# A change to a kernel

A Trainium2 kernel in Tile for eight cores. Each change is traced through the code before it is run; then its result is given, and at the end why.

## The kernel

This version passes the check below.

~~~python
import numpy as np
import ml_dtypes
import concourse.bass as bass
import concourse.tile as tile
from concourse import mybir
BF = mybir.dt.bfloat16
F32 = mybir.dt.float32
ACT = mybir.ActivationFunctionType
ALU = mybir.AluOpType
AX = mybir.AxisListType
NH, HD, RD, QR, KVR = 16, 128, 64, 192, 128
E, IM, ISH = 16, 352, 1408
EPS = 1e-5
ASCALE = 1.0 / float(np.sqrt(HD + RD))
def input_shard_spec():
    return {
        "L0_attn_x": (("core_a", "core_b"), None, None),
        "L0_c": (("core_a", "core_b"), None),
    }
def _slot_tiles(par):
    return [par, 1 - par, 3 - par, 2 + par]
def _tables():
    inv = 1.0 / 10000.0 ** (np.arange(0, RD, 2, dtype=np.float32) / RD)
    out = np.zeros((2, 128, 1792), np.float32)
    for par in range(2):
        tiles = _slot_tiles(par)
        pos = np.concatenate([np.arange(128) + 128 * t for t in tiles])
        fr = np.outer(inv, pos.astype(np.float32))
        out[par, :, 0:512] = np.tile(np.cos(fr), (4, 1))
        out[par, :, 512:1024] = np.tile(np.sin(fr), (4, 1))
        q0 = np.arange(128) + 128 * tiles[0]
        q1 = np.arange(128) + 128 * tiles[2]
        out[par, :, 1024:1280] = np.where(pos[None, :256] > q0[:, None], -1e30, 0.0)
        out[par, :, 1280:1792] = np.where(pos[None, :] > q1[:, None], -1e30, 0.0)
    return out.astype(ml_dtypes.bfloat16)
def _consts():
    a = np.zeros((128, 128 + 128 + 128 + 96), np.float32)
    a[:, 0:128] = np.eye(128)
    a[:, 128:256] = np.triu(np.ones((128, 128)))
    a[:, 256:384] = 1.0
    a[:, 384:480] = np.arange(96)[None, :]
    return a.astype(ml_dtypes.bfloat16)
NB = 8
def kernel(tc, ins, outs):
    nc = tc.nc
    PE = mybir.EngineType.PE
    x_d = ins["L0_attn_x"]
    out_d = outs[0]
    pid = nc.sync.partition_id()
    par = pid % 2
    cst_d = nc.inline_tensor(_consts(), name="cst_c")
    tab_d = nc.inline_tensor(_tables(), name="tab_c")
    def pool(name, bufs=1, side="left"):
        return tc.alloc_tile_pool(name=name, bufs=bufs, side=side)
    cp = pool("const")
    shp = pool("shw")
    atp = pool("attn")
    rot = pool("rot", bufs=2)
    stp = pool("start", side="right")
    srot = pool("srot", bufs=2, side="right")
    mm = nc.tensor.matmul
    cst = cp.tile([128, 480], BF, name="cst")
    ident, triu, ones, iota = cst[:, 0:128], cst[:, 128:256], cst[:, 256:384], cst[:, 384:480]
    c_sb = stp.tile([128, 4], BF, name="c_sb")
    x_sb = cp.tile([128, 4, 512], BF, name="x_sb")
    tabs = atp.tile([128, 1792], BF, name="tabs")
    nc.scalar.dma_start(c_sb[:], ins["L0_c"][0, :].rearrange("(p k) -> p k", k=4))
    nc.scalar.dma_start(cst[:], cst_d[:, :])
    offs = [par * 128, (1 - par) * 128, (3 - par) * 128, (2 + par) * 128]
    for s in range(4):
        nc.sync.dma_start(x_sb[:, s, :], x_d[0, bass.ds(offs[s], 128), :])
    wm = stp.tile([128, 4, 1024], BF, name="wm")
    wm2 = atp.tile([128, 4, 2048], BF, name="wm2")
    wmv = ins["L0_wmod"].rearrange("(p k) n -> p k n", k=4)
    nc.sync.dma_start(wm[:], wmv[:, :, 0:1024])
    wkvd = stp.tile([128, 4, 128], BF, name="wkvd")
    nc.sync.dma_start(wkvd[:], ins["L0_attn_wkv_down"].rearrange("(p k) n -> p k n", k=4))
    wkr = stp.tile([128, 4, 64], BF, name="wkr")
    nc.sync.dma_start(wkr[:], ins["L0_attn_wk_rope"].rearrange("(p k) n -> p k n", k=4))
    wqd0 = stp.tile([128, 4, 192], BF, name="wqd0")
    nc.sync.dma_start(wqd0[:], ins["L0_attn_wq_down"].rearrange("(p k) n -> p k n", k=4))
    nc.sync.dma_start(tabs[:], tab_d[bass.ds(par, 1), :, :].rearrange("o p n -> (o p) n"))
    wku = stp.tile([128, 2048], BF, name="wku")
    nc.sync.dma_start(wku[:], ins["L0_attn_wk_up"][:, :])
    wqr1 = stp.tile([128, 1024], BF, name="wqr1")
    wqr2 = stp.tile([128, 1024], BF, name="wqr2")
    nc.sync.dma_start(wqr1[:], ins["L0_attn_wq_rope"][0:128, :])
    nc.sync.dma_start(wqr2[0:64, :], ins["L0_attn_wq_rope"][128:192, :])
    nc.sync.dma_start(wqr2[64:128, :], ins["L0_attn_wq_rope"][128:192, :])
    wqu1 = stp.tile([128, 2048], BF, name="wqu1")
    wqu2 = stp.tile([128, 2048], BF, name="wqu2")
    nc.sync.dma_start(wqu1[:], ins["L0_attn_wq_up"][0:128, :])
    nc.sync.dma_start(wqu2[0:64, :], ins["L0_attn_wq_up"][128:192, :])
    nc.sync.dma_start(wqu2[64:128, :], ins["L0_attn_wq_up"][128:192, :])
    wvu = atp.tile([128, 2048], BF, name="wvu")
    nc.sync.dma_start(wvu[:], ins["L0_attn_wv_up"][:, :])
    wo = atp.tile([128, 16, 512], BF, name="wo")
    nc.sync.dma_start(wo[:], ins["L0_attn_wo"].rearrange("(h p) n -> p h n", p=128))
    nc.sync.dma_start(wm2[:], wmv[:, :, 1024:3072])
    rw = cp.tile([16, 512], BF, name="rw")
    nc.sync.dma_start(rw[:], ins["L0_ffn_router_w"][:, :])
    sgw = cp.tile([128, 4], BF, name="sgw")
    nc.sync.dma_start(sgw[:], ins["L0_ffn_sh_gate_w"].rearrange("(p k) o -> p (k o)", k=4))
    shg = shp.tile([128, 4, ISH], BF, name="shg")
    shu = shp.tile([128, 4, ISH], BF, name="shu")
    shd = shp.tile([128, 11, 512], BF, name="shd")
    nc.sync.dma_start(shg[:], ins["L0_ffn_sh_gate"].rearrange("(p k) n -> p k n", k=4))
    nc.sync.dma_start(shu[:], ins["L0_ffn_sh_up"].rearrange("(p k) n -> p k n", k=4))
    nc.sync.dma_start(shd[:], ins["L0_ffn_sh_down"].rearrange("(j p) n -> p j n", p=128))
    modT = cp.tile([128, 4, 4], F32, name="modT")
    ga_b = atp.tile([128, 512], F32, name="ga_b")
    gb_b = cp.tile([128, 512], F32, name="gb_b")
    x1 = cp.tile([128, 2, 512], F32, name="x1")
    h2n = cp.tile([128, 2, 512], BF, name="h2n")
    h2T = cp.tile([128, 4, 256], BF, name="h2T")
    st = cp.tile([128, 6, 6], F32, name="st")
    mv = cp.tile([128, 6, 2], F32, name="mv")
    rstd = cp.tile([128, 6], F32, name="rstd")
    mhalf = cp.tile([128, 4], F32, name="mhalf")
    nc.gpsimd.memset(mhalf[:], -0.5)
    rwT = cp.tile([128, 4, 17], BF, name="rwT")
    scb = cp.tile([128, 4, 128], BF, name="scb")
    sc = cp.tile([128, 4], BF, name="sc")
    def ln_rstd(i0, n):
        r = rstd[:, i0:i0 + n]
        nc.gpsimd.tensor_scalar(out=r, in0=mv[:, i0:i0 + n, 1], scalar1=EPS, scalar2=1.0, op0=ALU.add, op1=ALU.mult)
        nc.gpsimd.tensor_tensor(out=r, in0=r, in1=mhalf[:, 0:n], op=ALU.pow)
    pe_order = tc.manual_schedule(engines={PE})
    pe_order.__enter__()
    pa = tc.alloc_tile_pool(name="ps_a", bufs=1, space=bass.MemoryType.PSUM)
    scf = stp.tile([128, 4], F32, name="scf")
    nc.scalar.activation(scf[:], c_sb[:], ACT.Exp, scale=-1.0)
    nc.vector.tensor_scalar(out=scf[:], in0=scf[:], scalar1=1.0, scalar2=None, op0=ALU.add)
    nc.vector.reciprocal(scf[:], scf[:])
    nc.vector.tensor_tensor(out=sc[:], in0=c_sb[:], in1=scf[:], op=ALU.mult)
    for k in range(4):
        nc.gpsimd.tensor_copy(scb[:, k, :], sc[:, k:k + 1].to_broadcast([128, 128]))
    xn = stp.tile([128, 4, 512], BF, name="xn")
    hT = stp.tile([128, 4, 512], BF, name="hT")
    for s in range(4):
        nc.vector.bn_stats(st[:, s, :], x_sb[:, s, :])
        nc.vector.bn_aggr(mv[:, s, :], st[:, s, :])
    ln_rstd(0, 4)
    for s in range(4):
        nc.vector.tensor_scalar(out=xn[:, s, :], in0=x_sb[:, s, :], scalar1=mv[:, s, 0:1], scalar2=rstd[:, s:s + 1], op0=ALU.subtract, op1=ALU.mult)
    xnv = xn[:].rearrange("p s (h f) -> p s f h", f=4)
    def mod_cols(w, first):
        psm = pa.tile([128, 8], F32, name="psm", tag="b", bufs=2)
        wk = w.rearrange("p k (m h f) -> p k m f h", m=2, f=4)
        for mi in range(2):
            for f in range(4):
                for k in range(4):
                    mm(psm[:, mi * 4 + f:mi * 4 + f + 1], wk[:, k, mi, f, :], sc[:, k:k + 1], start=(k == 0), stop=(k == 3))
        nc.vector.tensor_copy(modT[:, first, :], psm[:, 0:4])
        nc.vector.tensor_scalar(out=modT[:, first + 1, :], in0=psm[:, 4:8], scalar1=1.0, scalar2=None, op0=ALU.add)
    mod_cols(wm[:], 0)
    for f in range(4):
        pst = pa.tile([128, 512], BF, name="pst", tag="a", bufs=2)
        for s in range(4):
            nc.tensor.transpose(pst[:, s * 128:(s + 1) * 128], xnv[:, s, f, :], ident)
        if f % 2 == 0:
            nc.vector.tensor_scalar(out=hT[:, f, :], in0=pst[:], scalar1=modT[:, 1, f:f + 1], scalar2=modT[:, 0, f:f + 1], op0=ALU.mult, op1=ALU.add)
        else:
            nc.scalar.activation(hT[:, f, :], pst[:], ACT.Identity, bias=modT[:, 0, f:f + 1], scale=modT[:, 1, f:f + 1])
    wkrA = stp.tile([128, 4, 2, 4, 32], BF, name="wkrA")
    for j in range(4):
        nc.gpsimd.tensor_copy(wkrA[:, :, :, j, :], wkr[:].rearrange("p k (two d) -> p k two d", two=2))
    wqd = stp.tile([128, 4, 128], BF, name="wqd")
    for j in range(2):
        nc.gpsimd.tensor_copy(wqd[:, :, j * 64:(j + 1) * 64], wqd0[:, :, 128:192])
    w1v = stp.tile([128, 4, 2, 128], BF, name="w1v")
    w2v = stp.tile([128, 4, 128], BF, name="w2v")
    for ab in range(2):
        nc.gpsimd.tensor_copy(w1v[:, :, ab, :].rearrange("p g (j d) -> p g j d", d=32),
                              wqr1[:].rearrange("p (g j two d) -> p two g j d", g=4, j=4, two=2)[:, ab, :, :, :])
        r = slice(64 * ab, 64 * ab + 64)
        nc.gpsimd.tensor_copy(w2v[r, :, :].rearrange("p g (j d) -> p g j d", d=32),
                              wqr2[r, :].rearrange("p (g j two d) -> p two g j d", g=4, j=4, two=2)[:, ab, :, :, :])
    cosT = tabs[:, 0:512]
    sinT = tabs[:, 512:1024]
    csq = stp.tile([128, 2, 2, 256], BF, name="csq")
    for ab in range(2):
        nc.gpsimd.tensor_copy(csq[:, 0, ab, :].rearrange("p (s t) -> p s t", s=2), cosT.rearrange("p (s t) -> p s t", s=4)[:, 0::2, :])
        nc.gpsimd.tensor_copy(csq[:, 1, ab, :].rearrange("p (s t) -> p s t", s=2), sinT.rearrange("p (s t) -> p s t", s=4)[:, 0::2, :])
    kvT = atp.tile([128, 512], BF, name="kvT")
    psk = pa.tile([128, 512], F32, name="psk", tag="b", bufs=2)
    for f in range(4):
        mm(psk[:], wkvd[:, f, :], hT[:, f, :], start=(f == 0), stop=(f == 3))
    nc.scalar.copy(kvT[:], psk[:])
    ql1 = stp.tile([128, 256], BF, name="ql1")
    ql2 = stp.tile([128, 256], BF, name="ql2")
    hown = hT[:].rearrange("p f (s t) -> p f s t", s=4)
    psq = pa.tile([128, 512], F32, name="psq", tag="b", bufs=2)
    for f in range(4):
        mm(psq[:, 0:256], wqd0[:, f, 0:128], hown[:, f, 0::2, :], start=(f == 0), stop=(f == 3))
    for f in range(4):
        mm(psq[:, 256:512], wqd[:, f, :], hown[:, f, 0::2, :], start=(f == 0), stop=(f == 3))
    nc.scalar.copy(ql1[:], psq[:, 0:256])
    nc.vector.tensor_copy(ql2[:], psq[:, 256:512])
    kr = atp.tile([128, 2, 512], BF, name="kr")
    kps = []
    for ab in range(2):
        p = pa.tile([128, 512], F32, name="psr", tag="pq", bufs=4)
        for f in range(4):
            mm(p[:], wkrA[:, f, ab, :, :].rearrange("p a b -> p (a b)"), hT[:, f, :], start=(f == 0), stop=(f == 3))
        kps.append(p)
    kt = stp.tile([128, 4, 512], BF, name="kt")
    for ab in range(2):
        nc.vector.tensor_tensor(out=kt[:, ab, :], in0=kps[ab][:], in1=cosT, op=ALU.mult)
        nc.vector.tensor_tensor(out=kt[:, 2 + ab, :], in0=kps[ab][:], in1=sinT, op=ALU.mult)
    nc.vector.tensor_tensor(out=kr[:, 0, :], in0=kt[:, 0, :], in1=kt[:, 3, :], op=ALU.subtract)
    nc.vector.tensor_tensor(out=kr[:, 1, :], in0=kt[:, 1, :], in1=kt[:, 2, :], op=ALU.add)
    kvt = atp.tile([128, 4, 128], BF, name="kvt")
    pst2 = pa.tile([128, 512], BF, name="pst2", tag="a", bufs=2)
    for s in range(4):
        nc.tensor.transpose(pst2[:, s * 128:(s + 1) * 128], kvT[:, s * 128:(s + 1) * 128], ident)
    nc.vector.tensor_copy(kvt[:].rearrange("p a b -> p (a b)"), pst2[:])
    wkT = stp.tile([128, 16, 128], BF, name="wkT")
    for g in range(4):
        pw = pa.tile([128, 512], BF, name="pw", tag="a", bufs=2)
        for j in range(4):
            h = 4 * g + j
            nc.tensor.transpose(pw[:, j * 128:(j + 1) * 128], wku[:, h * 128:(h + 1) * 128], ident)
        nc.scalar.copy(wkT[:, 4 * g:4 * g + 4, :].rearrange("p a b -> p (a b)"), pw[:])
    qr = atp.tile([128, 4, 2, 256], BF, name="qr")
    qabs = atp.tile([128, 16, 256], BF, name="qabs")
    for gp in range(2):
        pr = [pa.tile([128, 512], F32, name=f"pr{ab}", tag="pq", bufs=4) for ab in range(2)]
        for i in range(2):
            for ab in range(2):
                mm(pr[ab][:, i * 256:(i + 1) * 256], w1v[:, 2 * gp + i, ab, :], ql1[:], start=(i == 0), stop=False, skip_group_check=True)
        for i in range(2):
            for ab in range(2):
                r = slice(64 * ab, 64 * ab + 64)
                mm(pr[ab][:, i * 256:(i + 1) * 256], w2v[r, 2 * gp + i, :], ql2[r, :], start=False, stop=True, skip_group_check=True, tile_position=(64 * ab, 0))
        tq = srot.tile([128, 4, 512], BF, name="tq")
        for ab in range(2):
            for cs in range(2):
                nc.vector.tensor_tensor(out=tq[:, 2 * ab + cs, :], in0=pr[ab][:], in1=csq[:, cs, :, :].rearrange("p a b -> p (a b)"), op=ALU.mult)
        tv = tq[:].rearrange("p x (i t) -> p x i t", i=2)
        nc.gpsimd.tensor_tensor(out=qr[:, 2 * gp:2 * gp + 2, 0, :], in0=tv[:, 0, :, :], in1=tv[:, 3, :, :], op=ALU.subtract)
        nc.gpsimd.tensor_tensor(out=qr[:, 2 * gp:2 * gp + 2, 1, :], in0=tv[:, 2, :, :], in1=tv[:, 1, :, :], op=ALU.add)
    qcs = {}
    def q_content(g):
        pq = [pa.tile([128, 512], F32, name=f"pq{b}", tag="pq", bufs=4) for b in range(2)]
        for j in range(4):
            h = 4 * g + j
            mm(pq[j % 2][:, (j // 2) * 256:(j // 2 + 1) * 256], wqu1[:, h * 128:(h + 1) * 128], ql1[:], start=(j < 2), stop=False, skip_group_check=True)
        for j in range(4):
            h = 4 * g + j
            r = slice(64 * (j % 2), 64 * (j % 2) + 64)
            mm(pq[j % 2][:, (j // 2) * 256:(j // 2 + 1) * 256], wqu2[r, h * 128:(h + 1) * 128], ql2[r, :], start=False, stop=True, skip_group_check=True, tile_position=(64 * (j % 2), 0))
        qc = srot.tile([128, 2, 512], BF, name="qc")
        nc.scalar.copy(qc[:, 0, :], pq[0][:])
        nc.vector.tensor_copy(qc[:, 1, :], pq[1][:])
        qcs[g] = qc
    def q_absorb(g):
        for b in range(2):
            pq2 = pa.tile([128, 512], F32, name="pq2", tag="b", bufs=2)
            for i in range(2):
                mm(pq2[:, i * 256:(i + 1) * 256], wkT[:, 4 * g + 2 * i + b, :], qcs[g][:, b, i * 256:(i + 1) * 256], start=True, stop=True)
            o = qabs[:, 4 * g + b:4 * g + b + 3:2, :]
            i_ = pq2[:].rearrange("p (i t) -> p i t", i=2)
            if b == 0:
                nc.scalar.copy(o, i_)
            else:
                nc.vector.tensor_copy(o, i_)
    q_content(0)
    for g in range(1, 4):
        q_content(g)
        q_absorb(g - 1)
    q_absorb(3)
    pa.release()
    srot.release()
    stp.release()
    ewp = pool("expw", side="right")
    wgs = [ewp.tile([128, 4, IM], BF, name=f"wg{i}") for i in range(NB)]
    wus = [ewp.tile([128, 4, IM], BF, name=f"wu{i}") for i in range(NB)]
    wds = [ewp.tile([128, 3, 512], BF, name=f"wd{i}") for i in range(NB)]
    for i in range(NB):
        nc.gpsimd.memset(wds[i][0:16, 1:3, :], 0.0)
    def load_expert(e):
        i = e % NB
        nc.sync.dma_start(wgs[i][:], ins["L0_ffn_w_gate"][e].rearrange("(p k) n -> p k n", k=4))
        nc.sync.dma_start(wus[i][:], ins["L0_ffn_w_up"][e].rearrange("(p k) n -> p k n", k=4))
        nc.sync.dma_start(wds[i][:, 0, :], ins["L0_ffn_w_down"][e, 0:128, :])
        nc.sync.dma_start(wds[i][16:128, 1:3, :], ins["L0_ffn_w_down"][e, 128:352, :].rearrange("(j p) n -> p j n", p=112))
    for e in range(NB):
        load_expert(e)
    pb = tc.alloc_tile_pool(name="ps_b", bufs=1, space=bass.MemoryType.PSUM)
    groups = [(1, g) for g in range(4)] + [(0, g) for g in range(4)]
    T = {}
    WQ = {0: 256, 1: 512}
    def s_main(i, j):
        qt, g = groups[i]
        W = WQ[qt]
        if j == 0:
            T["S", i] = [pb.tile([128, 512], F32, name=f"S{jj}", tag=f"S{jj}", bufs=1) for jj in range(4)]
        mm(T["S", i][j][:, 0:W], qabs[:, 4 * g + j, qt * 128:(qt + 1) * 128], kvT[:, 0:W], start=True, stop=False)
    def s_rope(i):
        qt, g = groups[i]
        W = WQ[qt]
        for ab in range(2):
            for j in range(4):
                r = slice(32 * j, 32 * j + 32)
                mm(T["S", i][j][:, 0:W], qr[r, g, ab, qt * 128:(qt + 1) * 128], kr[r, ab, 0:W], start=False, stop=(ab == 1), tile_position=(32 * j, 0))
        mask = tabs[:, 1024:1280] if qt == 0 else tabs[:, 1280:1792]
        nmax = rot.tile([128, 4], F32, name="nmax")
        rs = rot.tile([128, 4], F32, name="rs")
        rr = rot.tile([128, 4], F32, name="rr")
        T["P", i] = []
        T["D", i] = []
        for j in range(4):
            sm = rot.tile([128, 512], F32, name="sm", bufs=3)
            nc.vector.tensor_tensor_reduce(out=sm[:, 0:W], in0=T["S", i][j][:, 0:W], in1=mask, scale=-ASCALE, scalar=1e30, op0=ALU.add, op1=ALU.min, accum_out=nmax[:, j:j + 1])
            pr_ = rot.tile([128, 512], BF, name="pr_", bufs=5)
            nc.scalar.activation(pr_[:, 0:W], sm[:, 0:W], ACT.Exp, bias=nmax[:, j:j + 1], scale=-1.0, accum_out=rs[:, j:j + 1])
            nc.vector.reciprocal(rr[:, j:j + 1], rs[:, j:j + 1])
            dg = rot.tile([128, 128], BF, name="dg", bufs=5)
            nc.gpsimd.tensor_scalar(out=dg[:], in0=ident, scalar1=rr[:, j:j + 1], scalar2=1.0, op0=ALU.mult, op1=ALU.mult)
            T["P", i].append(pr_)
            T["D", i].append(dg)
    def p_trans(i, j):
        qt, g = groups[i]
        W = WQ[qt]
        nk = W // 128
        if j == 0:
            T["PT", i] = rot.tile([128, 4, 4, 128], BF, name="PT")
        pt = pb.tile([128, 512], F32, name="pt", tag="pt", bufs=2)
        for t in range(nk):
            mm(pt[:, t * 128:(t + 1) * 128], T["P", i][j][:, t * 128:(t + 1) * 128], T["D", i][j][:], start=True, stop=True)
        eng = nc.scalar.copy if j == 1 else nc.vector.tensor_copy
        eng(T["PT", i][:, 0:nk, j, :], pt[:, 0:W].rearrange("p (t q) -> p t q", q=128))
    def av(i):
        qt, g = groups[i]
        nk = WQ[qt] // 128
        pol = pb.tile([128, 512], F32, name="pol", tag="pol", bufs=1)
        for t in range(nk):
            mm(pol[:], kvt[:, t, :], T["PT", i][:, t, :, :].rearrange("p a b -> p (a b)"), start=(t == 0), stop=(t == nk - 1))
        ol = rot.tile([128, 512], BF, name="ol")
        nc.scalar.copy(ol[:], pol[:])
        T["ol", i] = ol
    def vup(i):
        qt, g = groups[i]
        poh = pb.tile([128, 512], F32, name="poh", tag="pol", bufs=1)
        for j in range(4):
            mm(poh[:, j * 128:(j + 1) * 128], wvu[:, (4 * g + j) * 128:(4 * g + j + 1) * 128], T["ol", i][:, j * 128:(j + 1) * 128], start=True, stop=True)
        oh = rot.tile([128, 512], BF, name="oh")
        nc.scalar.copy(oh[:], poh[:])
        T["oh", i] = oh
    def wout(i):
        qt, g = groups[i]
        if g == 0:
            T["pso"] = pb.tile([128, 512], F32, name="pso", tag="pso", bufs=1)
        for j in range(4):
            mm(T["pso"][:], T["oh", i][:, j * 128:(j + 1) * 128], wo[:, 4 * g + j, :], start=(g == 0 and j == 0), stop=(g == 3 and j == 3))
        if g == 3:
            t1 = rot.tile([128, 512], F32, name="t1", bufs=1)
            nc.vector.tensor_tensor(out=t1[:], in0=T["pso"][:], in1=ga_b[:], op=ALU.mult)
            nc.vector.tensor_tensor(out=x1[:, qt, :], in0=t1[:], in1=x_sb[:, 2 * qt, :], op=ALU.add)
            nc.vector.bn_stats(st[:, 4 + qt, :], x1[:, qt, :])
            nc.vector.bn_aggr(mv[:, 4 + qt, :], st[:, 4 + qt, :])
            ln_rstd(4 + qt, 1)
            nc.vector.tensor_scalar(out=h2n[:, qt, :], in0=x1[:, qt, :], scalar1=mv[:, 4 + qt, 0:1], scalar2=rstd[:, 4 + qt:5 + qt], op0=ALU.subtract, op1=ALU.mult)
    h2v = h2n[:].rearrange("p s (h f) -> p s f h", f=4)
    def h2_trans(pl, s, tag, bufs):
        pst = pl.tile([128, 4, 128], BF, name="pst3", tag=tag, bufs=bufs)
        for f in range(4):
            nc.tensor.transpose(pst[:, f, :], h2v[:, s, f, :], ident)
        for f in range(4):
            o = h2T[:, f, s * 128:(s + 1) * 128]
            if f % 2 == 0:
                nc.vector.tensor_scalar(out=o, in0=pst[:, f, :], scalar1=modT[:, 3, f:f + 1], scalar2=modT[:, 2, f:f + 1], op0=ALU.mult, op1=ALU.add)
            else:
                nc.scalar.activation(o, pst[:, f, :], ACT.Identity, bias=modT[:, 2, f:f + 1], scale=modT[:, 3, f:f + 1])
    def gate_bcast(off, gt):
        psg = pb.tile([128, 512], F32, name="psg", tag="pt", bufs=2)
        for k in range(4):
            mm(psg[:], scb[:, k, :], wm2[:, k, off:off + 512], start=(k == 0), stop=(k == 3))
        sgn = rot.tile([128, 512], F32, name="sgn", bufs=1)
        nc.scalar.activation(gt[:], psg[:], ACT.Abs, scale=2.0)
        nc.vector.tensor_scalar(out=sgn[:], in0=psg[:], scalar1=0.0, scalar2=0.5, op0=ALU.is_ge, op1=ALU.subtract)
        nc.vector.scalar_tensor_tensor(out=gt[:], in0=gt[:], scalar=0.5, in1=sgn[:], op0=ALU.max, op1=ALU.mult)
    def mod2():
        psm = pb.tile([128, 8], F32, name="psm2", tag="pt", bufs=2)
        wk = wm2[:, :, 512:1536].rearrange("p k (m h f) -> p k m f h", m=2, f=4)
        for mi in range(2):
            for f in range(4):
                for k in range(4):
                    mm(psm[:, mi * 4 + f:mi * 4 + f + 1], wk[:, k, mi, f, :], sc[:, k:k + 1], start=(k == 0), stop=(k == 3))
        nc.vector.tensor_copy(modT[:, 2, :], psm[:, 0:4])
        nc.vector.tensor_scalar(out=modT[:, 3, :], in0=psm[:, 4:8], scalar1=1.0, scalar2=None, op0=ALU.add)
        prw = pb.tile([128, 4, 16], BF, name="prw", tag="pt", bufs=2)
        for f in range(4):
            nc.tensor.transpose(prw[:, f, :], rw[:].rearrange("e (h f) -> e f h", f=4)[:, f, :], ident[0:16, 0:16])
        nc.vector.tensor_copy(rwT[:, :, 0:16], prw[:])
        nc.vector.tensor_copy(rwT[:, :, 16:17], sgw[:].rearrange("p (k o) -> p k o", o=1))
    NG = len(groups)
    for j in range(4):
        s_main(0, j)
    s_rope(0)
    for i in range(NG):
        for j in range(4):
            if i + 1 < NG:
                s_main(i + 1, j)
            p_trans(i, j)
        if i >= 1:
            vup(i - 1)
        if i + 1 < NG:
            s_rope(i + 1)
        if i == 2:
            gate_bcast(0, ga_b)
        if i == 3:
            gate_bcast(1536, gb_b)
        if i >= 1:
            wout(i - 1)
        av(i)
        if i == 4:
            mod2()
        if i == 6:
            h2_trans(pb, 1, "pt", 2)
    vup(NG - 1)
    wout(NG - 1)
    pb.release()
    rot.release()
    atp.release()
    fp = pool("ffn")
    fr = pool("ffnr", bufs=2)
    pf = tc.alloc_tile_pool(name="ps_f", bufs=1, space=bass.MemoryType.PSUM)
    ash = fp.tile([128, 11, 256], BF, name="ash")
    def shared_up(s):
        for j in range(11):
            pg = pf.tile([128, 2, 128], F32, name="pgs", tag="g", bufs=2)
            for w, W in enumerate((shg, shu)):
                for f in range(4):
                    mm(pg[:, w, :], W[:, f, j * 128:(j + 1) * 128], h2T[:, f, s * 128:(s + 1) * 128], start=(f == 0), stop=(f == 3))
            sl = fr.tile([128, 128], BF, name="sls", bufs=3)
            nc.scalar.activation(sl[:], pg[:, 0, :], ACT.Silu)
            nc.vector.tensor_tensor(out=ash[:, j, s * 128:(s + 1) * 128], in0=pg[:, 1, :], in1=sl[:], op=ALU.mult)
    shared_up(1)
    h2_trans(pf, 0, "y", 2)
    plg = pf.tile([128, 2, 17], F32, name="plg", tag="y", bufs=2)
    for s in range(2):
        for f in range(4):
            mm(plg[:, s, :], h2T[:, f, s * 128:(s + 1) * 128], rwT[:, f, :], start=(f == 0), stop=(f == 3))
    lg = fp.tile([128, 2, 17], F32, name="lg")
    m8 = fp.tile([128, 2, 8], F32, name="m8")
    dl = fp.tile([128, 2, 16], F32, name="dl")
    ex = fp.tile([128, 2, 16], F32, name="ex")
    exs = fp.tile([128, 2], F32, name="exs")
    mk = fp.tile([128, 2, 16], BF, name="mk")
    pm = fp.tile([128, 2, 16], F32, name="pm")
    s4 = fp.tile([128, 2], F32, name="s4")
    comb = fp.tile([128, 2, 16], F32, name="comb")
    sg = fp.tile([128, 2], F32, name="sg")
    posm = fp.tile([128, 2, 16], F32, name="posm")
    econ = fp.tile([128, 32], F32, name="econ")
    nc.gpsimd.memset(econ[:], float(np.e))
    nc.vector.tensor_copy(lg[:], plg[:])
    for s in range(2):
        nc.vector.max(m8[:, s, :], lg[:, s, 0:16])
        nc.vector.tensor_scalar(out=mk[:, s, :], in0=lg[:, s, 0:16], scalar1=m8[:, s, 3:4], scalar2=None, op0=ALU.is_ge)
    for s in range(2):
        nc.vector.tensor_scalar(out=dl[:, s, :], in0=lg[:, s, 0:16], scalar1=m8[:, s, 0:1], scalar2=None, op0=ALU.subtract)
    nc.gpsimd.tensor_tensor(out=ex[:].rearrange("p a b -> p (a b)"), in0=econ[:], in1=dl[:].rearrange("p a b -> p (a b)"), op=ALU.pow)
    pcs = pf.tile([128, 2, 16], F32, name="pcs", tag="y", bufs=2)
    mm(pcs[:, 0, :], triu, mk[:, 0, :], start=True, stop=True)
    mm(pcs[:, 1, :], ones, mk[:, 0, :], start=True, stop=False)
    mm(pcs[:, 1, :], triu, mk[:, 1, :], start=False, stop=True)
    nc.vector.tensor_tensor(out=posm[:], in0=pcs[:], in1=mk[:], op=ALU.mult)
    nc.vector.tensor_scalar(out=posm[:], in0=posm[:], scalar1=-1.0, scalar2=None, op0=ALU.add)
    S = fp.tile([128, 2, 3, 16, 32], BF, name="S")
    Sw = fp.tile([128, 2, 3, 16, 32], BF, name="Sw")
    iob = iota.rearrange("p (i o r) -> p i o r", i=3, o=1).to_broadcast([128, 3, 16, 32])
    for s in range(2):
        nc.vector.tensor_tensor(out=S[:, s, :, :, :], in0=iob, in1=posm[:, s, :].rearrange("p (o e q) -> p o e q", o=1, q=1).to_broadcast([128, 3, 16, 32]), op=ALU.is_equal)
    nc.vector.reduce_sum(exs[:], ex[:], axis=AX.X)
    nc.vector.reciprocal(exs[:], exs[:])
    for s in range(2):
        nc.vector.scalar_tensor_tensor(out=pm[:, s, :], in0=ex[:, s, :], scalar=exs[:, s:s + 1], in1=mk[:, s, :], op0=ALU.mult, op1=ALU.mult, accum_out=s4[:, s:s + 1])
    nc.vector.tensor_scalar(out=s4[:], in0=s4[:], scalar1=1e-9, scalar2=None, op0=ALU.max)
    nc.vector.reciprocal(s4[:], s4[:])
    for s in range(2):
        nc.vector.tensor_scalar(out=comb[:, s, :], in0=pm[:, s, :], scalar1=s4[:, s:s + 1], scalar2=None, op0=ALU.mult)
    nc.scalar.activation(sg[:], lg[:, :, 16], ACT.Tanh, scale=0.5)
    nc.vector.tensor_scalar(out=sg[:], in0=sg[:], scalar1=1.0, scalar2=0.5, op0=ALU.add, op1=ALU.mult)
    for s in range(2):
        nc.gpsimd.tensor_tensor(out=Sw[:, s, :, :, :], in0=S[:, s, :, :, :], in1=comb[:, s, :].rearrange("p (o e q) -> p o e q", o=1, q=1).to_broadcast([128, 3, 16, 32]), op=ALU.mult)
    shared_up(0)
    acc = fp.tile([128, 2, 512], F32, name="acc")
    for s in range(2):
        py = pf.tile([128, 512], F32, name="py", tag="y", bufs=2)
        for j in range(11):
            mm(py[:], ash[:, j, s * 128:(s + 1) * 128], shd[:, j, :], start=(j == 0), stop=(j == 10))
        nc.vector.scalar_tensor_tensor(out=acc[:, s, :], in0=py[:], scalar=sg[:, s:s + 1], in1=gb_b[:], op0=ALU.mult, op1=ALU.mult)
        nc.gpsimd.tensor_tensor(out=acc[:, s, :], in0=acc[:, s, :], in1=x1[:, s, :], op=ALU.add)
    hs = fp.tile([128, 4, 3, 16, 32], BF, name="hs")
    for i in range(3):
        for f in range(4):
            pgt = pf.tile([128, 512], F32, name="pgt", tag="u", bufs=2)
            for s in range(2):
                mm(pgt[:], h2v[:, s, f, :], S[:, s, i, :, :].rearrange("p a b -> p (a b)"), start=(s == 0), stop=(s == 1))
            o = hs[:, f, i, :, :].rearrange("p a b -> p (a b)")
            if f % 2 == 0:
                nc.vector.tensor_scalar(out=o, in0=pgt[:], scalar1=modT[:, 3, f:f + 1], scalar2=modT[:, 2, f:f + 1], op0=ALU.mult, op1=ALU.add)
            else:
                nc.scalar.activation(o, pgt[:], ACT.Identity, bias=modT[:, 2, f:f + 1], scale=modT[:, 3, f:f + 1])
    STt = fp.tile([128, 12, 2, 128], BF, name="STt")
    for i in range(3):
        pstw = pf.tile([128, 4, 2, 128], BF, name="pstw", tag="y", bufs=2)
        for qd in range(4):
            for s in range(2):
                nc.tensor.transpose(pstw[:, qd, s, :], Sw[:, s, i, 4 * qd:4 * qd + 4, :].rearrange("p a b -> p (a b)"), ident)
        if i == 1:
            nc.scalar.copy(STt[:, i::3, :, :], pstw[:])
        else:
            nc.vector.tensor_copy(STt[:, i::3, :, :], pstw[:])
    pacc = [pf.tile([128, 512], F32, name=f"pacc{s}", tag=f"acc{s}", bufs=1) for s in range(2)]
    ae = {}
    def expert_up(e):
        i = e % NB
        pg = pf.tile([128, 3, 96], F32, name="pg", tag="g", bufs=2)
        pu = pf.tile([128, 3, 96], F32, name="pu", tag="u", bufs=2)
        for p_, W in ((pg, wgs[i]), (pu, wus[i])):
            for j, c0 in enumerate((0, 112, 224)):
                for f in range(4):
                    mm(p_[:, j, :], W[:, f, c0:c0 + 128], hs[:, f, :, e, :], start=(f == 0), stop=(f == 3))
        sl = fr.tile([128, 3, 96], BF, name="sle", bufs=3)
        nc.scalar.activation(sl[:], pg[:], ACT.Silu)
        a = fr.tile([128, 3, 96], BF, name="ae", bufs=8)
        nc.vector.tensor_tensor(out=a[:], in0=pu[:], in1=sl[:], op=ALU.mult)
        ae[e] = a
    ys = {}
    def quad_down(qd):
        for i in range(3):
            py = pf.tile([128, 512], F32, name="pyq", tag="y", bufs=2)
            for j in range(3):
                for q in range(4):
                    e = 4 * qd + q
                    mm(py[32 * q:32 * q + 32, :], ae[e][:, j, 32 * i:32 * i + 32], wds[e % NB][:, j, :], start=(j == 0), stop=(j == 2), tile_position=(0, 32 * q))
            y = fr.tile([128, 512], BF, name="y", bufs=7)
            if i == 1:
                nc.vector.tensor_copy(y[:], py[:])
            else:
                nc.scalar.copy(y[:], py[:])
            ys[qd, i] = y
        for q in range(4):
            if 4 * qd + q + NB < E:
                load_expert(4 * qd + q + NB)
    def quad_scatter(qd):
        for s in range(2):
            for i in range(3):
                mm(pacc[s][:], STt[:, 3 * qd + i, s, :], ys[qd, i][:], start=(qd == 0 and i == 0), stop=(qd == 3 and i == 2))
    for e in range(E):
        expert_up(e)
        if e % 4 == 0 and e >= 4:
            quad_down(e // 4 - 1)
        if e % 4 == 1 and e >= 5:
            quad_scatter(e // 4 - 1)
    quad_down(3)
    quad_scatter(3)
    pe_order.__exit__(None, None, None)
    fin = fp.tile([128, 2, 512], BF, name="fin")
    every = fp.tile([128, 2, 8, 512], BF, name="every")
    with tc.collective(replica_groups=[list(range(8))], shared_outs=[every[:]], sems=2) as cc:
        for s in range(2):
            tmp = fr.tile([128, 512], F32, name="tmp")
            nc.vector.tensor_tensor(out=tmp[:], in0=pacc[s][:], in1=gb_b[:], op=ALU.mult)
            nc.vector.tensor_tensor(out=fin[:, s, :], in0=tmp[:], in1=acc[:, s, :], op=ALU.add)
            cc.remote_dma_broadcast_einops(every[:, s, :, :], fin[:, s, :], remote_sem=cc.sems[s], repeat="R p f -> S p R f")
        for s in range(2):
            cc.wait_inc(cc.sems[s], 16, acquire=[every[:, s, :, :]])
            for r in range(8):
                b, pr2 = r // 2, r % 2
                t = _slot_tiles(pr2)[2 * s]
                nc.sync.dma_start(out_d[b, t * 128:(t + 1) * 128, :], every[:, s, r, :])
    pf.release()
    fr.release()
    fp.release()
    ewp.release()
    shp.release()
    cp.release()
~~~

## The check

Each version is built for the chip and then run in the instruction-level simulator with its race detector on. The run must end, and the outputs must be finite and agree with the reference within bounds. A version can fail by a data race, a semaphore race, a deadlock, NaN or inf, wrong values, a read of memory that it has not written, or a refusal by the build. The simulator fills memory that was never written with NaN and refuses most reads of bytes that still belong to an earlier tile. Tile gives a tile its slot at its first write; tiles of one tag take their slots in the order in which the code first writes them, while other ready work may be reordered; a deadlock over slots is found when the kernel is built. The race detector takes semaphore waits and drains, with what follows from them, as order. Queue order serves between TensorE's matmuls and transposes, except in the row-tile case below; on another engine it does not order a compute instruction's write after an earlier compute instruction's read, whatever the distance. It also counts as data races, when nothing orders them, two engines on one PSUM bank and 32-partition quadrant, reads included; two matmuls from different row tiles of one tiling mode into one bank and quadrant; and two Pool instructions in which different Q7 cores both read or both write the same 16 partitions, the cores being counted from each operand's start partition. A wait on an engine's compute instruction covers its earlier compute instructions. Most reads of SBUF or PSUM bytes last written under another tensor's name are refused, padding included.

## Change 1, to the kernel above

~~~diff
--- before.py
+++ after.py
@@ -3,6 +3,8 @@
 import concourse.bass as bass
 import concourse.tile as tile
 from concourse import mybir
+from concourse.libnrt import CoreAddress, get_dma_mask_from_physical
+from concourse.replica_groups import logical_to_physical_core_id
 BF = mybir.dt.bfloat16
 F32 = mybir.dt.float32
 ACT = mybir.ActivationFunctionType
@@ -40,7 +42,7 @@
     a[:, 256:384] = 1.0
     a[:, 384:480] = np.arange(96)[None, :]
     return a.astype(ml_dtypes.bfloat16)
-NB = 8
+NB = 11
 def kernel(tc, ins, outs):
     nc = tc.nc
     PE = mybir.EngineType.PE
@@ -101,12 +103,12 @@
     nc.sync.dma_start(rw[:], ins["L0_ffn_router_w"][:, :])
     sgw = cp.tile([128, 4], BF, name="sgw")
     nc.sync.dma_start(sgw[:], ins["L0_ffn_sh_gate_w"].rearrange("(p k) o -> p (k o)", k=4))
-    shg = shp.tile([128, 4, ISH], BF, name="shg")
-    shu = shp.tile([128, 4, ISH], BF, name="shu")
-    shd = shp.tile([128, 11, 512], BF, name="shd")
-    nc.sync.dma_start(shg[:], ins["L0_ffn_sh_gate"].rearrange("(p k) n -> p k n", k=4))
-    nc.sync.dma_start(shu[:], ins["L0_ffn_sh_up"].rearrange("(p k) n -> p k n", k=4))
-    nc.sync.dma_start(shd[:], ins["L0_ffn_sh_down"].rearrange("(j p) n -> p j n", p=128))
+    shg = shp.tile([128, 5632], BF, name="shg", tag="sh0", bufs=1)[:].rearrange("p (k n) -> p k n", k=4)
+    shu = shp.tile([128, 5632], BF, name="shu", tag="sh1", bufs=1)[:].rearrange("p (k n) -> p k n", k=4)
+    shd = shp.tile([128, 5632], BF, name="shd", tag="sh2", bufs=1)[:].rearrange("p (j n) -> p j n", j=11)
+    nc.sync.dma_start(shg, ins["L0_ffn_sh_gate"].rearrange("(p k) n -> p k n", k=4))
+    nc.sync.dma_start(shu, ins["L0_ffn_sh_up"].rearrange("(p k) n -> p k n", k=4))
+    nc.sync.dma_start(shd, ins["L0_ffn_sh_down"].rearrange("(j p) n -> p j n", p=128))
     modT = cp.tile([128, 4, 4], F32, name="modT")
     ga_b = atp.tile([128, 512], F32, name="ga_b")
     gb_b = cp.tile([128, 512], F32, name="gb_b")
@@ -274,19 +276,21 @@
     srot.release()
     stp.release()
     ewp = pool("expw", side="right")
-    wgs = [ewp.tile([128, 4, IM], BF, name=f"wg{i}") for i in range(NB)]
-    wus = [ewp.tile([128, 4, IM], BF, name=f"wu{i}") for i in range(NB)]
-    wds = [ewp.tile([128, 3, 512], BF, name=f"wd{i}") for i in range(NB)]
-    for i in range(NB):
-        nc.gpsimd.memset(wds[i][0:16, 1:3, :], 0.0)
-    def load_expert(e):
-        i = e % NB
-        nc.sync.dma_start(wgs[i][:], ins["L0_ffn_w_gate"][e].rearrange("(p k) n -> p k n", k=4))
-        nc.sync.dma_start(wus[i][:], ins["L0_ffn_w_up"][e].rearrange("(p k) n -> p k n", k=4))
-        nc.sync.dma_start(wds[i][:, 0, :], ins["L0_ffn_w_down"][e, 0:128, :])
-        nc.sync.dma_start(wds[i][16:128, 1:3, :], ins["L0_ffn_w_down"][e, 128:352, :].rearrange("(j p) n -> p j n", p=112))
+    ew = {}
+    def load_up(e):
+        t = ewp.tile([128, 2 * 1536], BF, name=f"ew{e}", tag=f"ew{e % NB}", bufs=1)
+        nc.gpsimd.memset(t[:, 2816:2848], 0.0)
+        nc.sync.dma_start(t[:, 0:1408].rearrange("p (k n) -> p k n", k=4), ins["L0_ffn_w_gate"][e].rearrange("(p k) n -> p k n", k=4))
+        nc.sync.dma_start(t[:, 1408:2816].rearrange("p (k n) -> p k n", k=4), ins["L0_ffn_w_up"][e].rearrange("(p k) n -> p k n", k=4))
+        ew[e] = t
+    wd = {}
+    def load_down(e, t):
+        v = t.rearrange("p (j n) -> p j n", j=3)
+        nc.sync.dma_start(v[:, 0:2, :], ins["L0_ffn_w_down"][e, 0:256, :].rearrange("(j p) n -> p j n", p=128))
+        nc.sync.dma_start(v[0:96, 2, :], ins["L0_ffn_w_down"][e, 256:352, :])
+        wd[e] = v
     for e in range(NB):
-        load_expert(e)
+        load_up(e)
     pb = tc.alloc_tile_pool(name="ps_b", bufs=1, space=bass.MemoryType.PSUM)
     groups = [(1, g) for g in range(4)] + [(0, g) for g in range(4)]
     T = {}
@@ -427,22 +431,18 @@
     fp = pool("ffn")
     fr = pool("ffnr", bufs=2)
     pf = tc.alloc_tile_pool(name="ps_f", bufs=1, space=bass.MemoryType.PSUM)
+    every = fp.tile([128, 8, 2, 2, 256], BF, name="every")
     ash = fp.tile([128, 11, 256], BF, name="ash")
-    def shared_up(s):
-        for j in range(11):
-            pg = pf.tile([128, 2, 128], F32, name="pgs", tag="g", bufs=2)
-            for w, W in enumerate((shg, shu)):
-                for f in range(4):
-                    mm(pg[:, w, :], W[:, f, j * 128:(j + 1) * 128], h2T[:, f, s * 128:(s + 1) * 128], start=(f == 0), stop=(f == 3))
-            sl = fr.tile([128, 128], BF, name="sls", bufs=3)
-            nc.scalar.activation(sl[:], pg[:, 0, :], ACT.Silu)
-            nc.vector.tensor_tensor(out=ash[:, j, s * 128:(s + 1) * 128], in0=pg[:, 1, :], in1=sl[:], op=ALU.mult)
-    shared_up(1)
-    h2_trans(pf, 0, "y", 2)
-    plg = pf.tile([128, 2, 17], F32, name="plg", tag="y", bufs=2)
-    for s in range(2):
-        for f in range(4):
-            mm(plg[:, s, :], h2T[:, f, s * 128:(s + 1) * 128], rwT[:, f, :], start=(f == 0), stop=(f == 3))
+    def bank(shape, dt, name):
+        return pf.tile(shape, dt, name=name, tag="b", bufs=6)
+    def shared_up(s, j):
+        pg = bank([128, 2, 128], F32, "pgs")
+        for w, W in enumerate((shg, shu)):
+            for f in range(4):
+                mm(pg[:, w, :], W[:, f, j * 128:(j + 1) * 128], h2T[:, f, s * 128:(s + 1) * 128], start=(f == 0), stop=(f == 3))
+        sl = fr.tile([128, 128], BF, name="sls", bufs=3)
+        nc.scalar.activation(sl[:], pg[:, 0, :], ACT.Silu)
+        nc.vector.tensor_tensor(out=ash[:, j, s * 128:(s + 1) * 128], in0=pg[:, 1, :], in1=sl[:], op=ALU.mult)
     lg = fp.tile([128, 2, 17], F32, name="lg")
     m8 = fp.tile([128, 2, 8], F32, name="m8")
     dl = fp.tile([128, 2, 16], F32, name="dl")
@@ -451,53 +451,81 @@
     mk = fp.tile([128, 2, 16], BF, name="mk")
     pm = fp.tile([128, 2, 16], F32, name="pm")
     s4 = fp.tile([128, 2], F32, name="s4")
-    comb = fp.tile([128, 2, 16], F32, name="comb")
+    comb = fp.tile([128, 2, 16], BF, name="comb")
     sg = fp.tile([128, 2], F32, name="sg")
-    posm = fp.tile([128, 2, 16], F32, name="posm")
+    posm = fp.tile([128, 2, 16], BF, name="posm")
     econ = fp.tile([128, 32], F32, name="econ")
-    nc.gpsimd.memset(econ[:], float(np.e))
-    nc.vector.tensor_copy(lg[:], plg[:])
-    for s in range(2):
-        nc.vector.max(m8[:, s, :], lg[:, s, 0:16])
-        nc.vector.tensor_scalar(out=mk[:, s, :], in0=lg[:, s, 0:16], scalar1=m8[:, s, 3:4], scalar2=None, op0=ALU.is_ge)
-    for s in range(2):
-        nc.vector.tensor_scalar(out=dl[:, s, :], in0=lg[:, s, 0:16], scalar1=m8[:, s, 0:1], scalar2=None, op0=ALU.subtract)
-    nc.gpsimd.tensor_tensor(out=ex[:].rearrange("p a b -> p (a b)"), in0=econ[:], in1=dl[:].rearrange("p a b -> p (a b)"), op=ALU.pow)
-    pcs = pf.tile([128, 2, 16], F32, name="pcs", tag="y", bufs=2)
-    mm(pcs[:, 0, :], triu, mk[:, 0, :], start=True, stop=True)
-    mm(pcs[:, 1, :], ones, mk[:, 0, :], start=True, stop=False)
-    mm(pcs[:, 1, :], triu, mk[:, 1, :], start=False, stop=True)
-    nc.vector.tensor_tensor(out=posm[:], in0=pcs[:], in1=mk[:], op=ALU.mult)
-    nc.vector.tensor_scalar(out=posm[:], in0=posm[:], scalar1=-1.0, scalar2=None, op0=ALU.add)
     S = fp.tile([128, 2, 3, 16, 32], BF, name="S")
     Sw = fp.tile([128, 2, 3, 16, 32], BF, name="Sw")
-    iob = iota.rearrange("p (i o r) -> p i o r", i=3, o=1).to_broadcast([128, 3, 16, 32])
-    for s in range(2):
-        nc.vector.tensor_tensor(out=S[:, s, :, :, :], in0=iob, in1=posm[:, s, :].rearrange("p (o e q) -> p o e q", o=1, q=1).to_broadcast([128, 3, 16, 32]), op=ALU.is_equal)
-    nc.vector.reduce_sum(exs[:], ex[:], axis=AX.X)
-    nc.vector.reciprocal(exs[:], exs[:])
-    for s in range(2):
-        nc.vector.scalar_tensor_tensor(out=pm[:, s, :], in0=ex[:, s, :], scalar=exs[:, s:s + 1], in1=mk[:, s, :], op0=ALU.mult, op1=ALU.mult, accum_out=s4[:, s:s + 1])
-    nc.vector.tensor_scalar(out=s4[:], in0=s4[:], scalar1=1e-9, scalar2=None, op0=ALU.max)
-    nc.vector.reciprocal(s4[:], s4[:])
-    for s in range(2):
-        nc.vector.tensor_scalar(out=comb[:, s, :], in0=pm[:, s, :], scalar1=s4[:, s:s + 1], scalar2=None, op0=ALU.mult)
-    nc.scalar.activation(sg[:], lg[:, :, 16], ACT.Tanh, scale=0.5)
-    nc.vector.tensor_scalar(out=sg[:], in0=sg[:], scalar1=1.0, scalar2=0.5, op0=ALU.add, op1=ALU.mult)
-    for s in range(2):
-        nc.gpsimd.tensor_tensor(out=Sw[:, s, :, :, :], in0=S[:, s, :, :, :], in1=comb[:, s, :].rearrange("p (o e q) -> p o e q", o=1, q=1).to_broadcast([128, 3, 16, 32]), op=ALU.mult)
-    shared_up(0)
+    nc.gpsimd.memset(econ[:], float(np.e))
+    def route_logits():
+        plg = bank([128, 2, 17], F32, "plg")
+        for s in range(2):
+            for f in range(4):
+                mm(plg[:, s, :], h2T[:, f, s * 128:(s + 1) * 128], rwT[:, f, :], start=(f == 0), stop=(f == 3))
+        nc.vector.tensor_copy(lg[:], plg[:])
+        for s in range(2):
+            nc.vector.max(m8[:, s, :], lg[:, s, 0:16])
+            nc.vector.tensor_scalar(out=mk[:, s, :], in0=lg[:, s, 0:16], scalar1=m8[:, s, 3:4], scalar2=None, op0=ALU.is_ge)
+        for s in range(2):
+            nc.vector.tensor_scalar(out=dl[:, s, :], in0=lg[:, s, 0:16], scalar1=m8[:, s, 0:1], scalar2=None, op0=ALU.subtract)
+        nc.gpsimd.tensor_tensor(out=ex[:].rearrange("p a b -> p (a b)"), in0=econ[:], in1=dl[:].rearrange("p a b -> p (a b)"), op=ALU.pow)
+    def route_pos():
+        pcs = bank([128, 2, 16], F32, "pcs")
+        mm(pcs[:, 0, :], triu, mk[:, 0, :], start=True, stop=True)
+        mm(pcs[:, 1, :], ones, mk[:, 0, :], start=True, stop=False)
+        mm(pcs[:, 1, :], triu, mk[:, 1, :], start=False, stop=True)
+        nc.vector.tensor_tensor(out=posm[:], in0=pcs[:], in1=mk[:], op=ALU.mult)
+        nc.vector.tensor_scalar(out=posm[:], in0=posm[:], scalar1=-1.0, scalar2=None, op0=ALU.add)
+    def route_weights():
+        nc.vector.reduce_sum(exs[:], ex[:], axis=AX.X)
+        nc.vector.reciprocal(exs[:], exs[:])
+        for s in range(2):
+            nc.vector.scalar_tensor_tensor(out=pm[:, s, :], in0=ex[:, s, :], scalar=exs[:, s:s + 1], in1=mk[:, s, :], op0=ALU.mult, op1=ALU.mult, accum_out=s4[:, s:s + 1])
+        nc.vector.tensor_scalar(out=s4[:], in0=s4[:], scalar1=1e-9, scalar2=None, op0=ALU.max)
+        nc.vector.reciprocal(s4[:], s4[:])
+        for s in range(2):
+            nc.vector.tensor_scalar(out=comb[:, s, :], in0=pm[:, s, :], scalar1=s4[:, s:s + 1], scalar2=None, op0=ALU.mult)
+        nc.scalar.activation(sg[:], lg[:, :, 16], ACT.Tanh, scale=0.5)
+        nc.vector.tensor_scalar(out=sg[:], in0=sg[:], scalar1=1.0, scalar2=0.5, op0=ALU.add, op1=ALU.mult)
+    def cols(v, s):
+        return v[:, s, :].rearrange("p (e q) -> p e q", q=1).to_broadcast([128, 16, 32])
+    def one_hot(s, i):
+        io = iota[:, 32 * i:32 * i + 32].rearrange("p (o r) -> p o r", o=1).to_broadcast([128, 16, 32])
+        nc.vector.tensor_tensor(out=S[:, s, i, :, :], in0=io, in1=cols(posm, s), op=ALU.is_equal)
+    def one_hot_w(s, i):
+        nc.gpsimd.tensor_tensor(out=Sw[:, s, i, :, :], in0=S[:, s, i, :, :], in1=cols(comb, s), op=ALU.mult)
+    for j in range(11):
+        shared_up(1, j)
+    h2_trans(pf, 0, "b", 6)
+    route_logits()
+    for j in range(11):
+        shared_up(0, j)
+        if j == 1:
+            route_pos()
+        if j == 2:
+            route_weights()
+        if 3 <= j < 9:
+            one_hot((j - 3) % 2, (j - 3) // 2)
+            one_hot_w((j - 3) % 2, (j - 3) // 2)
+    for e in range(0, 6, 3):
+        t = shp.tile([128, 5632], BF, name=f"wd{e}", tag=f"sh{e // 3}", bufs=1)
+        for q in range(3):
+            load_down(e + q, t[:, 1536 * q:1536 * (q + 1)])
     acc = fp.tile([128, 2, 512], F32, name="acc")
     for s in range(2):
-        py = pf.tile([128, 512], F32, name="py", tag="y", bufs=2)
+        py = bank([128, 512], F32, "py")
         for j in range(11):
             mm(py[:], ash[:, j, s * 128:(s + 1) * 128], shd[:, j, :], start=(j == 0), stop=(j == 10))
         nc.vector.scalar_tensor_tensor(out=acc[:, s, :], in0=py[:], scalar=sg[:, s:s + 1], in1=gb_b[:], op0=ALU.mult, op1=ALU.mult)
         nc.gpsimd.tensor_tensor(out=acc[:, s, :], in0=acc[:, s, :], in1=x1[:, s, :], op=ALU.add)
+    t = shp.tile([128, 5632], BF, name="wd6", tag="sh2", bufs=1)
+    for q in range(3):
+        load_down(6 + q, t[:, 1536 * q:1536 * (q + 1)])
     hs = fp.tile([128, 4, 3, 16, 32], BF, name="hs")
     for i in range(3):
         for f in range(4):
-            pgt = pf.tile([128, 512], F32, name="pgt", tag="u", bufs=2)
+            pgt = bank([128, 512], F32, "pgt")
             for s in range(2):
                 mm(pgt[:], h2v[:, s, f, :], S[:, s, i, :, :].rearrange("p a b -> p (a b)"), start=(s == 0), stop=(s == 1))
             o = hs[:, f, i, :, :].rearrange("p a b -> p (a b)")
@@ -506,8 +534,8 @@
             else:
                 nc.scalar.activation(o, pgt[:], ACT.Identity, bias=modT[:, 2, f:f + 1], scale=modT[:, 3, f:f + 1])
     STt = fp.tile([128, 12, 2, 128], BF, name="STt")
-    for i in range(3):
-        pstw = pf.tile([128, 4, 2, 128], BF, name="pstw", tag="y", bufs=2)
+    def slot_trans(i):
+        pstw = bank([128, 4, 2, 128], BF, "pstw")
         for qd in range(4):
             for s in range(2):
                 nc.tensor.transpose(pstw[:, qd, s, :], Sw[:, s, i, 4 * qd:4 * qd + 4, :].rearrange("p a b -> p (a b)"), ident)
@@ -515,65 +543,82 @@
             nc.scalar.copy(STt[:, i::3, :, :], pstw[:])
         else:
             nc.vector.tensor_copy(STt[:, i::3, :, :], pstw[:])
-    pacc = [pf.tile([128, 512], F32, name=f"pacc{s}", tag=f"acc{s}", bufs=1) for s in range(2)]
     ae = {}
     def expert_up(e):
-        i = e % NB
-        pg = pf.tile([128, 3, 96], F32, name="pg", tag="g", bufs=2)
-        pu = pf.tile([128, 3, 96], F32, name="pu", tag="u", bufs=2)
-        for p_, W in ((pg, wgs[i]), (pu, wus[i])):
-            for j, c0 in enumerate((0, 112, 224)):
+        pg = bank([128, 3, 96], F32, "pg")
+        pu = bank([128, 3, 96], F32, "pu")
+        for p_, o in ((pg, 0), (pu, 1408)):
+            for j in range(3):
                 for f in range(4):
-                    mm(p_[:, j, :], W[:, f, c0:c0 + 128], hs[:, f, :, e, :], start=(f == 0), stop=(f == 3))
+                    c = o + f * IM + j * 128
+                    mm(p_[:, j, :], ew[e][:, c:c + 128], hs[:, f, :, e, :], start=(f == 0), stop=(f == 3))
         sl = fr.tile([128, 3, 96], BF, name="sle", bufs=3)
         nc.scalar.activation(sl[:], pg[:], ACT.Silu)
-        a = fr.tile([128, 3, 96], BF, name="ae", bufs=8)
+        a = fp.tile([128, 3, 96], BF, name=f"ae{e}")
         nc.vector.tensor_tensor(out=a[:], in0=pu[:], in1=sl[:], op=ALU.mult)
         ae[e] = a
+    for e in range(E):
+        expert_up(e)
+        if e + NB < E:
+            load_up(e + NB)
+        if 5 <= e < 9:
+            t = ewp.tile([128, 2 * 1536], BF, name=f"wdx{e}", tag=f"ew{e}", bufs=1)
+            for q in range(2):
+                if 9 + 2 * (e - 5) + q < E:
+                    load_down(9 + 2 * (e - 5) + q, t[:, 1536 * q:1536 * (q + 1)])
+        if 2 <= e < 5:
+            slot_trans(e - 2)
+    pacc = [pf.tile([128, 2, 256], F32, name=f"pacc{s}", tag=f"acc{s}", bufs=1) for s in range(2)]
+    tiles = [(qd, i) for qd in range(4) for i in range(3)]
     ys = {}
-    def quad_down(qd):
-        for i in range(3):
-            py = pf.tile([128, 512], F32, name="pyq", tag="y", bufs=2)
+    def down(c, n):
+        py = bank([128, 2, 256], F32, "pyq")
+        for u in range(2):
+            qd, i = tiles[2 * n + u]
             for j in range(3):
+                k = 128 if j < 2 else 96
                 for q in range(4):
                     e = 4 * qd + q
-                    mm(py[32 * q:32 * q + 32, :], ae[e][:, j, 32 * i:32 * i + 32], wds[e % NB][:, j, :], start=(j == 0), stop=(j == 2), tile_position=(0, 32 * q))
-            y = fr.tile([128, 512], BF, name="y", bufs=7)
-            if i == 1:
-                nc.vector.tensor_copy(y[:], py[:])
-            else:
-                nc.scalar.copy(y[:], py[:])
-            ys[qd, i] = y
-        for q in range(4):
-            if 4 * qd + q + NB < E:
-                load_expert(4 * qd + q + NB)
-    def quad_scatter(qd):
-        for s in range(2):
-            for i in range(3):
-                mm(pacc[s][:], STt[:, 3 * qd + i, s, :], ys[qd, i][:], start=(qd == 0 and i == 0), stop=(qd == 3 and i == 2))
-    for e in range(E):
-        expert_up(e)
-        if e % 4 == 0 and e >= 4:
-            quad_down(e // 4 - 1)
-        if e % 4 == 1 and e >= 5:
-            quad_scatter(e // 4 - 1)
-    quad_down(3)
-    quad_scatter(3)
+                    mm(py[32 * q:32 * q + 32, u, :], ae[e][0:k, j, 32 * i:32 * i + 32], wd[e][0:k, j, c * 256:(c + 1) * 256], start=(j == 0), stop=(j == 2), tile_position=(0, 32 * q))
+        y = fr.tile([128, 2, 256], BF, name="y", bufs=4)
+        for u in range(2):
+            nc.vector.tensor_tensor(out=y[:, u, :], in0=py[:, u, :], in1=gb_b[:, c * 256:(c + 1) * 256], op=ALU.mult)
+        ys[n] = y
+    def scatter(c, n):
+        for u in range(2):
+            for s in range(2):
+                mm(pacc[s][:, c, :], STt[:, 2 * n + u, s, :], ys[n][:, u, :], start=(n == 0 and u == 0), stop=(n == 5 and u == 1))
+    def peer(k, node):
+        phys = logical_to_physical_core_id(k, node)
+        return phys, CoreAddress.from_physical(phys)
+    with tc.collective(replica_groups=[list(range(8))], shared_outs=[every[:]], sems=2) as cc:
+        cc.wait_entry_barrier(synchronizes=[every[:, 1:8, :, :, :]])
+        for c in range(2):
+            for n in range(6):
+                down(c, n)
+                if n >= 1:
+                    scatter(c, n - 1)
+            scatter(c, 5)
+            for s in range(2):
+                nc.vector.tensor_tensor(out=every[:, 0, c, s, :], in0=pacc[s][:, c, :], in1=acc[:, s, c * 256:(c + 1) * 256], op=ALU.add)
+            for arm in tc.SwitchCoreId([mybir.EngineType.Pool], n=128):
+                r = arm.logical % 8
+                to, ca = peer(arm.logical - r, arm.node_id_4)
+                if r != 0:
+                    cc.remote_dma(every[:, r, c, :, :], every[:, 0, c, :, :], remote_sem=cc.sems[c], pid=ca.pnc, routing_id=ca.rid,
+                                  dma_engine_mask=get_dma_mask_from_physical(int(arm) % 128, to))
+                else:
+                    n_in = 0
+                    for r2 in range(1, 8):
+                        fr2 = logical_to_physical_core_id(arm.logical + r2, arm.node_id_4)
+                        n_in += bin(get_dma_mask_from_physical(fr2, to)).count("1")
+                    cc.wait_inc(cc.sems[c], n_in, acquire=[every[:, 1:8, c, :, :]])
+            for s in range(2):
+                for pr2 in range(2):
+                    t = _slot_tiles(pr2)[2 * s]
+                    eng = nc.sync if pr2 == 0 else nc.scalar
+                    eng.dma_start(out_d[:, t * 128:(t + 1) * 128, c * 256:(c + 1) * 256].rearrange("b p n -> p b n"), every[:, pr2::2, c, s, :])
     pe_order.__exit__(None, None, None)
-    fin = fp.tile([128, 2, 512], BF, name="fin")
-    every = fp.tile([128, 2, 8, 512], BF, name="every")
-    with tc.collective(replica_groups=[list(range(8))], shared_outs=[every[:]], sems=2) as cc:
-        for s in range(2):
-            tmp = fr.tile([128, 512], F32, name="tmp")
-            nc.vector.tensor_tensor(out=tmp[:], in0=pacc[s][:], in1=gb_b[:], op=ALU.mult)
-            nc.vector.tensor_tensor(out=fin[:, s, :], in0=tmp[:], in1=acc[:, s, :], op=ALU.add)
-            cc.remote_dma_broadcast_einops(every[:, s, :, :], fin[:, s, :], remote_sem=cc.sems[s], repeat="R p f -> S p R f")
-        for s in range(2):
-            cc.wait_inc(cc.sems[s], 16, acquire=[every[:, s, :, :]])
-            for r in range(8):
-                b, pr2 = r // 2, r % 2
-                t = _slot_tiles(pr2)[2 * s]
-                nc.sync.dma_start(out_d[b, t * 128:(t + 1) * 128, :], every[:, s, r, :])
     pf.release()
     fr.release()
     fp.release()
~~~

### Trace

1. The diff, hunk by hunk.
 - Imports: `CoreAddress`, `get_dma_mask_from_physical`, `logical_to_physical_core_id`.
 - `NB` goes from 8 to 11.
 - `shg`, `shu`, `shd` become views of flat [128, 5632] tiles, tags `sh0` to `sh2`, bufs=1.
 - Expert gate and up weights share one [128, 3072] tile per tag `ew{e % 11}`; down weights go into freed `sh*` and `ew*` slots.
 - `every` moves to the head of `fp` as [128, 8, 2, 2, 256]. PSUM in `pf` becomes one tag `b` (6) plus `acc0`, `acc1`.
 - Routing is split into functions; `comb` and `posm` become bf16.
 - `expert_up`, `down` and `scatter` are rewritten, with the down projection in two column halves.
 - The broadcast becomes an entry barrier, a core switch, `remote_dma` to rank 0 and a `wait_inc` on rank 0.

2. Space while attention runs, in bytes per partition: `cp` 17920, `shp` 3 x 11264 = 33792, `atp` 58880, `rot` 29120, together 139712. `ewp` is 11 x 6144 = 67584, giving 207296. The Trainium skill's SBUF page leaves about 208 KiB, so about 5500 remain. The old `ewp` was 8 x 8704 = 69632, so this phase shrinks. In the last phase `fp` is about 67072 and `fr` 6592; with `cp`, `shp` and `ewp` this is about 193000. Space holds.

3. Do the expert reads stay inside written bytes? `c = o + f * IM + j * 128`. For gate f=3, j=2: 1056+256 = 1312 to 1440, running into the up weights, which are written. For up f=3, j=2: 1408+1312 = 2720 to 2848; the last 32 columns come from `memset(t[:, 2816:2848], 0.0)`. Output rows 96 to 127 of j=2 are finite junk. `k = 128 if j < 2 else 96` keeps them out of the down product, and `v[0:96, 2, :]` writes exactly the rows read. Closed.

4. Slots. `load_up(11)` reuses `ew0` after `expert_up(0)`; the last, 15, reuses `ew4` after e=4. `wdx5` takes `ew5` after `expert_up(5)` for experts 9 and 10; `wdx8` takes `ew8` for 15 only, 16 being excluded by `< E`. `sh0` and `sh1` are refilled after the last `shared_up(0, 10)` with experts 0 to 5, and `sh2` after the `shd` matmuls with 6 to 8. All sixteen entries of `wd` exist. Every reuse follows its last reader in code order, so no slot cycle appears.

5. PSUM. Six `b` banks plus two accumulators make eight. `pstw` is 4 x 2 x 128 x 2 = 2048 bytes, one bank. In `down`, u=0 finishes j=0 to 2 in each quadrant before u=1 starts. The PSUM page says a start clears bits, not data, over the bank and the written quadrants, so u=0's finished sums survive. `pacc[s][:, 0, :]` is likewise complete before c=1 starts in the same bank. The Vector read of c=0 against the PE write of c=1 in that bank is a dependency Tile serializes. All `tile_position=(0, 32 * q)` use row tile 0, for K=128 and K=96 alike.

6. Numbers. `posm` holds integers from -1 to 255, with products up to 256 before the decrement; bf16 represents these exactly. `comb` in bf16 meets a 0/1 factor whose product was already rounded to bf16. `gb_b` is equal on all partitions, because `scb` broadcasts one vector, so moving its multiply before the scatter is linear. The six `one_hot` calls for j=3 to 8 cover (0,0), (1,0), (0,1), (1,1), (0,2), (1,2). `route_pos` at j=1 and `route_weights` at j=2 precede them. Each Vector operation on PSUM has one PSUM input. Values hold.

7. Pool neighbours: `one_hot_w`, the memsets and the `acc` add all start at partition 0, so each Q7 core keeps its own 16 partitions. This gives no race.

8. The gather, traced on rank 0. Vector writes `every[:, 0, c, s, :]` for s=0 and 1. Ranks 1 to 7 send `every[:, 0, c, :, :]` into `every[:, r, c, :, :]` on rank 0. Rank 0 waits for `n_in`, the summed popcounts of the seven masks, on `cc.sems[c]`, one semaphore per half. The sender's mask is built from the same physical pair, so the counts agree as far as printed; how `remote_dma` spreads its increments is not printed. Every core waits at the entry barrier, so a peer's write follows the earlier use of those bytes.

9. The same code on rank 3. The switch takes `if r != 0:` and only sends. Its own slots 1 to 7 are the question: who writes them there? Every `remote_dma` targets `to`, the core at `arm.logical - r`, which is rank 0. Vector writes slot 0 only. So on ranks 1 to 7 no instruction fills `every[:, 1:8]`. The barrier is a wait, and no printed line shows it writing data.

10. Is that memory read on rank 3? The output loop lies outside the `for arm` block and has no rank condition: `eng.dma_start(out_d[...], every[:, pr2::2, c, s, :])`. With pr2=0 it reads slots 0, 2, 4, 6; with pr2=1 it reads 1, 3, 5, 7. Seven of the eight slots are unwritten under the name `every` on that core. `wait_inc(..., acquire=...)` would order the read, but only rank 0 executes it.

11. What do those bytes hold? `fp` follows `shp` on the left, where `atp` stood, and `every` is its first tile, 16384 bytes. `tabs` (3584 bytes), `wm2` and their neighbours occupied that start, give or take placement. The bytes were therefore last written under an attention tile's name, or never. The check refuses such a read. The removed `remote_dma_broadcast_einops` used to fill all eight slots on every core, with a 16-count wait on each; that coverage went with it. If only rank 0's output were compared, values would be right, but the refusal concerns the read itself.

12. Weighing. Layout, slots, banks and numerics hold. The one fault that follows on every schedule is the unconditional store on ranks 1 to 7 reading `every` slots that no one filled on those cores. It is met at c=0, at the first stores. A pass remains possible if the barrier's `synchronizes` claims those bytes for `every` or if only rank 0 is held to the rule; the printed lines do not show that. The forecast is a read of another tile's or unwritten memory.

Verdict before the run: it reads memory that it has not written, or goes out of bounds (chance of passing: 40 in 100).

### Result

The version read memory that it had not written, or went out of bounds.

~~~text
concourse.bass_interp.WorkerFailure: Worker process crashed during simulation: 2 (exit code 1), 3 (exit code 1), 4 (exit code 1), 5 (exit code 1), 6 (exit code 1), 7 (exit code 1), 8 (exit code 1)
Worker 2 raised RuntimeError: Attempt to read data for sbuf tensor every_1305 (id: 222) accessed memory that's potentially conflicting with
- wm2_125 (line 75, id: 11)
(The other workers' errors are in this exception's `raised`, and on stderr.)
~~~

## Trying a fix

Steps 9 to 11 found it. `every_1305` is `every`, and `wm2_125` is the released attention tile `wm2` on its bytes. Workers 2 to 8 are likely ranks 1 to 7, where slots 1 to 7 stay unfilled. The stores belong in rank 0's arm.

~~~diff
--- before.py
+++ after.py
@@ -614,9 +614,8 @@
                         n_in += bin(get_dma_mask_from_physical(fr2, to)).count("1")
                     cc.wait_inc(cc.sems[c], n_in, acquire=[every[:, 1:8, c, :, :]])
-            for s in range(2):
-                for pr2 in range(2):
-                    t = _slot_tiles(pr2)[2 * s]
-                    eng = nc.sync if pr2 == 0 else nc.scalar
-                    eng.dma_start(out_d[:, t * 128:(t + 1) * 128, c * 256:(c + 1) * 256].rearrange("b p n -> p b n"), every[:, pr2::2, c, s, :])
+                    for s in range(2):
+                        for pr2 in range(2):
+                            t = _slot_tiles(pr2)[2 * s]
+                            nc.gpsimd.dma_start(out_d[:, t * 128:(t + 1) * 128, c * 256:(c + 1) * 256].rearrange("b p n -> p b n"), every[:, pr2::2, c, s, :])
     pe_order.__exit__(None, None, None)
     pf.release()
~~~

Only rank 0 now reads slots 1 to 7, and inside its arm the reads wait for `n_in`. The switch holds Pool alone, so the stores move to `nc.gpsimd`; no space is added. Ranks 1 to 7 leave their outputs unwritten, which fails if every core's output is compared. The mask counts and the end of rank 0's own run have not been shown either. A pass is slightly likelier than not. Chance of passing: 55 in 100.

The patched version passed the check.

The pass confirms that the stores outside the switch were the reads refused; it was not run on a chip. The patch cures the fault: no core reads a slot that nothing filled. It gives up the `nc.sync` and `nc.scalar` split of the stores, now on Pool's queue, and ranks 1 to 7 no longer write `out_d`. The check passes all the same, so likely only rank 0's output is judged.

## Why change 1 failed

The rule that decides is the check's own: most reads of bytes last written under another tensor's name are refused. It holds on each core separately, so a slot filled on rank 0 owns nothing on rank 3. Before the change the broadcast filled each slot on every core. Without the repair, on a chip (not run), ranks 1 to 7 would store stale bytes, and rank 0's result would not change.

The trace in hindsight. The forecast was right, and by the real cause. Step 9 and the read that step 10 finds decided it. Step 11 left open whether the bytes were another tile's or never written; the message settles that for the read that it reports.

One clause of step 10 is false: it says of `wait_inc` that "only rank 0 executes it". By default it executes nothing; it declares a count for which later accesses to the `acquire=` buffers wait, and the join pads the other arms up to the largest total. The finding does not depend on this.

The space sums recount correctly: 17920, 139712, 207296, 67072, 6592. Step 8 left the increments of `remote_dma` open; the patched version passed with the same masks and counts.

To carry over. When a broadcast to every core is replaced by a gather to one, check whether the reads after the switch still run on the other cores, and who writes each slot there under that tile's name.
